# A change to a kernel

A Trainium2 kernel in raw Bass. Each change is traced through the code before it is run; then its result is given, and at the end why.

## The inputs

From the reference program:

~~~python
kernel_name = 'mk_perceiver_d1_seqx_r8_4dff60'
~~~

The reference program's inputs, by name, type and shape:

~~~text
x: float32 [64, 64, 128]
ctx_1024: float32 [64, 128, 128]
L0_xattn_Wq: float32 [128, 128]
L0_xattn_bq: float32 [128]
L0_xattn_Wk: float32 [128, 128]
L0_xattn_bk: float32 [128]
L0_xattn_Wv: float32 [128, 128]
L0_xattn_bv: float32 [128]
L0_xattn_Wo: float32 [128, 128]
L0_xattn_bo: float32 [128]
L0_xattn_gamma: float32 [128]
L0_xattn_beta: float32 [128]
L0_attn_Wq: float32 [128, 128]
L0_attn_bq: float32 [128]
L0_attn_Wk: float32 [128, 128]
L0_attn_bk: float32 [128]
L0_attn_Wv: float32 [128, 128]
L0_attn_bv: float32 [128]
L0_attn_Wo: float32 [128, 128]
L0_attn_bo: float32 [128]
L0_ffn_shared_w1: float32 [512, 128]
L0_ffn_shared_w2: float32 [128, 512]
L0_ffn_experts_w1: float32 [8, 512, 128]
L0_ffn_experts_w2: float32 [8, 128, 512]
L0_ffn_gate_w: float32 [8, 128]
~~~

## The kernel

This version passes the check below. Parts that the changes do not touch are left out, as marked.

~~~python
import numpy as np
import concourse.bass as bass
from concourse import mybir
from contextlib import ExitStack
F32 = mybir.dt.float32
F16 = mybir.dt.float16
BF16 = mybir.dt.bfloat16
U32 = mybir.dt.uint32
I32 = mybir.dt.int32
ALU = mybir.AluOpType
ACT = mybir.ActivationFunctionType
AX = mybir.AxisListType
B, S, SK, D = 64, 64, 128, 128
HEADS = 16
HD = D // HEADS
P = 128
EPS = 1e-5
E, HID = 8, 512
XSCALE = float(HD) ** -0.5
ASCALE = float(D) ** -0.5
MASKED = -1e30
CONSTS = 53
NT = B * S // P
HALVES = 16
PAIRS = 2
CB = 4
UNITS = 8
VW = 2 * HD + 1
NE = E + 1
CH = HID // P
RING = 4
FIRST = -3
HL = 2
ROWS_B = 2 * HL * HD
PAIR = HEADS // UNITS
GT = 4
FG = NT // GT
AHEAD = 3
EARLY = 2
BEFORE = 6
BT = 2
BR = BT * P
U_N = GT * P
BU = CH // 2
T = B * S
REGION = T + BR
ROW = D + 2
BLOCKS = -(-((2 * T + E * (BR - 1)) // BR) // 8) * 8
LB = 8
N0 = BEFORE * CH
N1 = N0 + BLOCKS * BU
NU = N1 + (FG - BEFORE) * CH
NOWHERE = 1 << 20
ROWS = ["xbq", "xbk", "xbv", "xbo", "abq", "abk", "abv", "abo", "gamma", "beta"]
MATS = ["xWq", "xWk", "xWv", "xWo", "aWq", "aWk", "aWv", "aWo"]
MISC = [("xnT", 0, 2, 0), ("lg", 0, 0, 0), ("qk", 0, -2, 1),
        ("v2", 1, -2, 0), ("s", 1, -2, 1),
        ("q", 2, 2, 0), ("oT", 2, -1, 1),
        ("ctxT", 3, 2, 0), ("y", 3, -1, 1),
        ("k", 4, 2, 0), ("rank", 4, 0, 0), ("pT", 4, -2, 1),
        ("v", 5, 1, 1), ("z", 5, -2, 0),
        ("x1T", 7, -1, 1)]
ONCE = ("lg", "rank")
GATE_STEPS = 9
PARTS = ((0, NT - 16), (NT - 16, NT - 8), (NT - 8, NT))
PART_AT = {HALVES - 5: 0, HALVES - 1: 1}
LAST = len(PARTS) - 1
LOOPED = 10
SENT = {HALVES - 5: (0, 0, 0, 0, 0, 0, 1, 1), HALVES - 4: (1,) * 8, HALVES - 3: (1,) * 8, HALVES - 2: (1,) * 8,
        HALVES - 1: (1, 1, 1, 1, 1, 1, 0, 0), HALVES: (2, 2, 2, 1, 0, 0, 3, 0), HALVES + 1: (0, 0, 3, 3, 0, 0, 0, 0)}
assert all(PARTS[part][1] <= 2 * (h - 3) and h >= LOOPED for h, part in PART_AT.items())
WEIGHTS_FROM = HALVES * 8 + 2
VALUES_AT = ((2,), (2,), (), (3, 2), (2,), (2,), (2,), (2,))
ON_POOL = (1, 4, 6)
WSCALE = 256.0
SLOT_OF = {n: s for n, s, _, _ in MISC}
def valid(h):
    return not isinstance(h, int) or 0 <= h < HALVES
def runs(name, h):
    return valid(h) and (name not in ONCE or isinstance(h, int) and h in PART_AT)
def need(eng, sem, value):
    if not isinstance(value, int) or value > 0:
        eng.wait_ge(sem, value)
def perceiver(nc, x, ctx, mats, rows, sw1, sw2, ew1, ew2, gate_w, out):
    es = ExitStack()
    with es:
        def sb(name, shape, dt=F32):
            return es.enter_context(nc.sbuf_tensor(name, shape, dt))
        def sem(name):
            return es.enter_context(nc.semaphore(name))
        attention = ExitStack()
        def asb(name, shape, dt=F32):
            return attention.enter_context(nc.sbuf_tensor(name, shape, dt))
        x_all = sb("x_all", [P, NT, D])
        x2T = sb("x2T", [P, HL, NT * P], F16)
        rows_of = sb("rows_of", [P, NT, 2, ROW])
        ident = sb("ident", [P, P])
        neg_ident = sb("neg_ident", [P, P], BF16)
        causal = sb("causal", [P, P])
        minus_half = sb("minus_half", [P, 2])
        eps2 = sb("eps2", [P, 2])
        scratch = sb("scratch", [P, 8])
        row_in = sb("row_in", [len(ROWS), D])
        vec = sb("vec", [P, len(ROWS) + E])
        bcast = sb("bcast", [P, 4, D])
        gate_in = sb("gate_in", [E, D])
        gateT = vec[:, len(ROWS):len(ROWS) + E]
        gate_hi = sb("gate_hi", [P, E], F16)
        gate_lo = sb("gate_lo", [P, E], F16)
        iota8 = sb("iota8", [P, E])
        before = sb("before", [P, P], F16)
        ones16 = sb("ones16", [P, P], F16)
        region = sb("region", [P, E])
        block_no = sb("block_no", [1, BLOCKS + 1])
        block_no_i = sb("block_no_i", [1, BLOCKS + 1], I32)
        fills = sb("fills", [1, T // BR])
        fills_i = sb("fills_i", [1, T // BR], I32)
        upto = sb("upto", [1, E, E])
        padding = sb("padding", [P, BT, ROW])
        wait_mark = sb("wait_mark", [P, 1])
        exp_mark = sb("exp_mark", [P, 1])
        w_in = sb("w_in", [P, 4, CH, P])
        W1_hi = sb("W1_hi", [P, NE * HID], F16)
        W1_lo = sb("W1_lo", [P, NE * HID], F16)
        W2_hi = sb("W2_hi", [P, NE * HID], F16)
        W2_lo = sb("W2_lo", [P, NE * HID], F16)
        lg = sb("lg", [P, NT, E])
        top = sb("top", [P, NT, 8])
        idx = sb("idx", [P, NT, 8], U32)
        idxf = sb("idxf", [P, NT, 2])
        gates = sb("gates", [P, NT, 2])
        second_exp = sb("second_exp", [P, NT])
        chosen = [sb(f"chosen{n}", [P, NT, E], F16) for n in range(2)]
        either = sb("either", [P, NT, E], F16)
        row_at = sb("row_at", [P, NT, E])
        row_pick = sb("row_pick", [P, NT, E])
        row_f = sb("row_f", [P, NT, 2])
        row_no = sb("row_no", [P, 2, NT], U32)
        per_tile = sb("per_tile", [P, len(PARTS), E], F16)
        load = sb("load", [1, E])
        fill = sb("fill", [1, E, T // BR])
        nblocks = sb("nblocks", [1, E])
        last_block = sb("last_block", [1, E])
        blocks_upto = sb("blocks_upto", [1, E, E])
        passed = sb("passed", [1, BLOCKS + 1, E])
        blocks_passed = sb("blocks_passed", [1, BLOCKS + 1, E])
        block_expert = sb("block_expert", [1, BLOCKS + 1])
        block_row = sb("block_row", [1, BLOCKS + 1])
        expert_first = sb("expert_first", [1, BLOCKS + 1])
        w_col = sb("w_col", [1, BLOCKS + 1], I32)
        row0 = sb("row0", [1, BLOCKS + 1], I32)
        pad0 = sb("pad0", [1, E], I32)
        mv = sb("mv", [P, 4, 2, 2])
        st = sb("st", [P, 4, 2, 6])
        rstd = sb("rstd", [P, 4, 2])
        vpe = sb("vpe", [P, 4, 2])
        x2n = sb("x2n", [P, 2, D])
        WT = asb("WT", [P, len(MATS), D])
        ctx_in = asb("ctx_in", [P, 2, CB, D])
        xn = asb("xn", [P, 2, D])
        xnT_sb = asb("xnT_sb", [P, 2 * P])
        cT = [asb(f"cT{r}", [P, CB * SK]) for r in range(2)]
        q_parts = asb("q_parts", [P, HL, CB * S], F16)
        k_parts = asb("k_parts", [P, HL, CB * SK], F16)
        Qs = [asb(f"Qs{r}", [P, HEADS, CB, S], F16) for r in range(2)]
        Ks = [asb(f"Ks{r}", [P, HEADS, SK], F16) for r in range(2)]
        V_hi = [asb(f"V_hi{r}", [P, PAIRS, HEADS, VW], F16) for r in range(2)]
        V_lo = [asb(f"V_lo{r}", [P, PAIRS, HEADS, VW], F16) for r in range(2)]
        m_bf = asb("m_bf", [P, 2 * UNITS, 4], BF16)
        p32 = asb("p32", [P, 2, 512])
        mat_in = p32[:, :, :].rearrange("p a (m d) -> p (a m) d", d=D)
        p_hi = asb("p_hi", [P, 4, 512], F16)
        p_lo = asb("p_lo", [P, 4, 512], F16)
        rden = asb("rden", [P, 2, 16])
        O_tok = asb("O_tok", [P, PAIRS, HEADS, HD])
        OT = asb("OT", [P, 2 * P])
        yb = asb("yb", [P, 2, D])
        yn = asb("yn", [P, 2, D])
        yg = asb("yg", [P, 2, D])
        xb = asb("xb", [P, 2, D])
        x1 = [asb(f"x1_{r}", [P, 2, D]) for r in range(2)]
        x1b = [asb(f"x1b_{r}", [P, 2, D]) for r in range(2)]
        x1n = asb("x1n", [P, 2, D])
        x1T_sb = asb("x1T_sb", [P, 2 * P])
        QT = asb("QT", [P, 2 * P])
        KT = asb("KT", [P, 2 * P])
        V2 = asb("V2", [P, 2, D])
        sm = asb("sm", [P, 2, P])
        smax = asb("smax", [P, 2])
        nbias = asb("nbias", [P, 2])
        rs = asb("rs", [P, 2])
        rrs = asb("rrs", [P, 2])
        P2 = asb("P2", [P, 2, P])
        P2T = asb("P2T", [P, 2 * P])
        attention.close()
        h32 = [sb(f"h32_{r}", [P, U_N]) for r in range(RING)]
        h_hi = [sb(f"h_hi{r}", [P, U_N], F16) for r in range(RING)]
        h_lo = [sb(f"h_lo{r}", [P, U_N], F16) for r in range(RING)]
        row_info = [sb(f"row_info{r}", [P, BT, 2]) for r in range(LB)]
        xT = [sb(f"xT{r}", [P, HL, BR], F16) for r in range(LB)]
        y_sb = [sb(f"y_sb{r}", [P, BT, D]) for r in range(RING)]
        yt = [sb(f"yt{g}", [P, 2, GT, D]) for g in range(FG)]
        listed = nc.dram_tensor("listed", (E * REGION + BR, ROW), F32).ap()
        results = nc.dram_tensor("results", (2 * T, D), F32).ap()
        q_rows = nc.dram_tensor("q_rows", (2, P, HL, CB * S), F16).ap()
        k_rows = nc.dram_tensor("k_rows", (2, HL, P, HL, CB * SK), F16).ap()
        bank = [es.enter_context(nc.psum_tensor(f"bank{n}", [P, 512], F32)) for n in range(8)]
        T_ps = bank[0:2]
        M_ps = bank[2:4]
        PV_ps = bank[4:6]
        X_ps = bank[6:8]
        XB = {n: X_ps[b] for n, _, _, b in MISC}
        W_ps = bank[2:6]
        G_ps = X_ps[0]
        U_ps = bank[0:4]
        Y_ps = bank[4:6]
        R_ps = X_ps[0]
        x_mats_in, a_mats_in = sem("x_mats_in"), sem("a_mats_in")
        rows_in, x_in, ctx_loaded = sem("rows_in"), sem("x_in"), sem("ctx_loaded")
        w_loaded = [sem(f"w_loaded{r}") for r in range(4)]
        gate_loaded, gate_split = sem("gate_loaded"), sem("gate_split")
        consts_pool = sem("consts_pool")
        setup_pe, setup_ev, setup_dve = sem("setup_pe"), sem("setup_ev"), sem("setup_dve")
        mm = {n: sem(f"mm_{n}") for n in SLOT_OF}
        ev = {n: sem(f"ev_{n}") for n in SLOT_OF}
        m_done, max_done = sem("m_done"), sem("max_done")
        t_done, exp_done = sem("t_done"), sem("exp_done")
        v_done, norm_done, norm_step = sem("v_done"), sem("norm_done"), sem("norm_step")
        p_hi_done, p_lo_dve, p_lo_pool = sem("p_hi_done"), sem("p_lo_dve"), sem("p_lo_pool")
        q_hi_ready, k_hi_ready, v_hi_ready = sem("q_hi_ready"), sem("k_hi_ready"), sem("v_hi_ready")
        q_written, k_written, stacked = sem("q_written"), sem("k_written"), sem("stacked")
        zeroed = sem("zeroed")
        LN = ["x", "y", "x1", "x2"]
        stat = {n: sem(f"stat_{n}") for n in LN}
        vpe_done = {n: sem(f"vpe_{n}") for n in LN}
        rstd_done = {n: sem(f"rstd_{n}") for n in LN}
        normed = {n: sem(f"normed_{n}") for n in LN}
        xb_done, yg_done, x1_done, x1b_done = sem("xb_done"), sem("yg_done"), sem("x1_done"), sem("x1b_done")
        x2_done = ev["z"]
        sm_max, nbias_done, p2_done, rrs_done = sem("sm_max"), sem("nbias_done"), sem("p2_done"), sem("rrs_done")
        x2_hi_done, x2T_in, rows_copied = sem("x2_hi_done"), sem("x2T_in"), sem("rows_copied")
        wt_pe, wt_hi, wt_lo = sem("wt_pe"), sem("wt_hi"), sem("wt_lo")
        top_done, gate_step, gate_exp = sem("top_done"), sem("gate_step"), sem("gate_exp")
        u_done, silu_done, hhi_done, hlo_done = sem("u_done"), sem("silu_done"), sem("hhi_done"), sem("hlo_done")
        d_done, y_done = sem("d_done"), sem("y_done")
        picked, placed, padded = sem("picked"), sem("placed"), sem("padded")
        table, tables_ready = sem("table"), sem("tables_ready")
        row_step, rows_full, block_seen = sem("row_step"), sem("rows_full"), sem("block_seen")
        listed_done = sem("listed_done")
        loaded = [sem(f"loaded{r}") for r in range(LB)]
        scattered = [sem(f"scattered{r}") for r in range(RING)]
        yt_loaded = [sem(f"yt_loaded{g}") for g in range(FG)]
        yt_summed, odd_summed, routed_added = sem("yt_summed"), sem("odd_summed"), sem("routed_added")
        stored = sem("stored")
        block = es.enter_context(nc.Block())
        x_v = x.rearrange("(t two) s d -> (two s) t d", two=2)
        out_v = out.rearrange("(t two) s d -> (two s) t d", two=2)
        ctx_v = ctx.rearrange("b k d -> k b d")
        def two_tiles(h):
            return slice(2 * h, 2 * h + 2) if isinstance(h, int) else bass.ds(h * 2, 2)
        def one_tile(h, t):
            return slice(2 * h + t, 2 * h + t + 1) if isinstance(h, int) else bass.ds(h * 2 + t, 1)
        def half_cols(h):
            return slice(2 * P * h, 2 * P * (h + 1)) if isinstance(h, int) else bass.ds(h * (2 * P), 2 * P)
        def most_steps(eng, step, setup):
            for h in range(FIRST, 4):
                if h == 0:
                    setup()
                step(h, h % 2)
            with eng.Fori(2, LOOPED // 2) as i:
                step(i * 2, 0)
                step(i * 2 + 1, 1)
            for h in range(LOOPED, HALVES + 2):
                step(h, h % 2)
        def beside(h):
            return PART_AT.get(h) if isinstance(h, int) else None
        def weights_at(h, s):
            n = h * UNITS + s - WEIGHTS_FROM if isinstance(h, int) else -1
            slots = (HALVES + 2) * UNITS - WEIGHTS_FROM
            twice = 2 * NE - slots
            if not 0 <= n < slots:
                return range(0)
            n2 = n - (slots - twice)
            return range(n, n + 1) if n2 < 0 else range(slots - twice + 2 * n2, slots - twice + 2 * n2 + 2)
        def low_of(h, s):
            if s in ON_POOL:
                return p_lo_pool, h * len(ON_POOL) + ON_POOL.index(s) + 1
            others = [n for n in range(UNITS) if n not in ON_POOL]
            return p_lo_dve, h * len(others) + others.index(s) + 1
        def low_part(eng, h, s):
            eng.wait_ge(p_hi_done, UNITS * h + s + 1)
            need(eng, v_done, UNITS * h + s - 3)
            eng.tensor_tensor(p_lo[:, s % 4, :], p32[:, s % 2, :], p_hi[:, s % 4, :],
                              ALU.subtract).then_inc(low_of(h, s)[0], 1)
        def bank_free(eng, name, h):
            at = [n for n, *_ in MISC].index(name)
            own = MISC[at][3]
            for back in list(range(at - 1, -1, -1)) + list(range(len(MISC) - 1, at, -1)):
                n, _, rel, b = MISC[back]
                hh = h + rel - (1 if back > at else 0)
                if b == own and runs(n, hh):
                    eng.wait_ge(ev[n], PART_AT[hh] + 1 if n in ONCE else (hh + 1) * (2 if n == "z" else 1))
                    return
        def one(n):
            return slice(n, n + 1) if isinstance(n, int) else bass.ds(n, 1)
        @block.sync
        def _(sp):
            def load_mats(first, loaded_sem):
                for n in range(first, first + 4):
                    sp.dma_start(mat_in[:, n, :], mats[n]).then_inc(loaded_sem, 16)
            def load_x(h):
                tiles = two_tiles(h)
                need(sp, x_in, 16 * h)
                sp.dma_start(x_all[:, tiles, :], x_v[:, tiles, :]).then_inc(x_in, 16)
            def write_parts(h, r):
                sp.wait_ge(ev["q"], h + 1)
                sp.dma_start(q_rows[r], q_parts[:, :, :]).then_inc(q_written, 16)
                sp.wait_ge(ev["k"], h + 1)
                for part in range(HL):
                    sp.dma_start(k_rows[r, part],
                                 k_parts[:, part:part + 1, :].broadcast_to([P, HL, CB * SK])).then_inc(k_written, 16)
            def stack(h, r):
                sp.wait_ge(q_written, 16 * h + 16)
                sp.wait_ge(k_written, 32 * h + 32)
                need(sp, t_done, UNITS * (h - 1))
                if not isinstance(h, int) or h < 2:
                    sp.wait_ge(zeroed, 2)
                q_from = q_rows[r].rearrange("(h i) l (b q) -> b (i l) h q", i=HD, b=CB)
# ... lines 329 to 334 left out
            def load_ctx(h, r):
                batches = slice(CB * h, CB * h + CB) if isinstance(h, int) else bass.ds(h * CB, CB)
                need(sp, mm["ctxT"], h - 1)
                need(sp, ctx_loaded, 16 * h)
                sp.dma_start(ctx_in[:, r, :, :],
                             ctx_v[:, batches, :]).then_inc(ctx_loaded, 16)
            def x2_rows(h):
                sp.wait_ge(rows_full, h + 1)
                need(sp, x2T_in, 32 * h)
                need(sp, rows_copied, 16 * h)
                for t in range(2 * h, 2 * h + 2):
                    sp.dma_start_transpose(x2T[:, :, t * P:t * P + P], rows_of[:, t, 0, 0:D].bitcast(F16)).then_inc(x2T_in, 16)
                sp.dma_start(rows_of[:, 2 * h:2 * h + 2, 1, 0:D],
                             rows_of[:, 2 * h:2 * h + 2, 0, 0:D]).then_inc(rows_copied, 16)
            def load_weight(n):
                e = n // 2
                w = ((ew1, ew2)[n % 2][e] if e < E else (sw1, sw2)[n % 2])
                need(sp, wt_pe, n - 3)
                sp.dma_start(w_in[:, n % 4, :, :],
                             w.rearrange("(c p) d -> p c d", p=P) if n % 2 == 0 else w.rearrange("d (c h) -> d c h", h=P)
                             ).then_inc(w_loaded[n % 4], 16)
            def turn(h, r):
                if valid(h + 2):
                    load_x(h + 2)
                if valid(h + 1):
                    load_ctx(h + 1, 1 - r)
                write_parts(h, r)
                if valid(h - 5):
                    x2_rows(h - 5)
                stack(h, r)
# ... lines 365 to 369 left out
            load_x(1)
            for h in range(HALVES):
                turn(h, h % 2)
            for n in range(4):
                load_weight(n)
            for h in range(HALVES - 2, HALVES + 3):
                for slot in range(UNITS):
                    if slot == 3:
# ... lines 378 to 389 left out
            sp.wait_ge(padded, 16 * (E + 1))
            sp.wait_ge(listed_done, 16 * 2 * NT)
            def fetch(i):
                for b in range(LB):
                    need(sp, scattered[b % RING], i * (32 * LB // RING) + 32 * (b // RING - 1))
                    if i > 0:
                        sp.wait_ge(u_done, i * (LB * BU) + N0 + (b + 1 - LB) * BU)
                    first = sp.value_load(row0[0:1, one(i * LB + b)], min_val=0, max_val=E * REGION)
                    sp.dma_start_transpose(xT[b][:, :, :], listed[bass.ds(first, BR), 0:D].bitcast(F16)).then_inc(loaded[b], 16)
                    sp.dma_start(row_info[b][:, :, :], listed[bass.ds(first, BR), D:ROW].rearrange("(a p) d -> p a d", p=P)
                                 ).then_inc(loaded[b], 16)
# ... lines 401 to 416 left out
        def _(pool):
# ... lines 418 to 430 left out
            def root(n, h):
                i = LN.index(n)
                pool.wait_ge(stat[n], h * 4 + 4)
                need(pool, normed[n], h * 2)
                pool.tensor_tensor(vpe[:, i, :], mv[:, i, :, 1], eps2[:, :], ALU.add).then_inc(vpe_done[n], 1)
                pool.wait_ge(vpe_done[n], h + 1)
                pool.tensor_tensor(rstd[:, i, :], vpe[:, i, :], minus_half[:, :], ALU.pow).then_inc(rstd_done[n], 1)
            def send(part, m):
                t0, t1 = PARTS[part]
                n, t = m // (t1 - t0), t0 + m % (t1 - t0)
                if m == 0:
                    pool.wait_ge(rows_copied, 16 * (t1 // 2))
                if t == t0:
                    pool.wait_ge(placed, 2 * part + 1 + n)
                pool.indirect_dma_start(out=listed[:, :], out_offset=bass.IndirectOffsetOnAxis(ap=row_no[:, n, t:t + 1], axis=0),
                                        in_=rows_of[:, t, n, :], in_offset=None).then_inc(listed_done, 16)
            sends = iter([(part, m) for part, (t0, t1) in enumerate(PARTS) for m in range(2 * (t1 - t0))])
            def send_next():
                send(*next(sends))
            def step(h, r):
                for s in range(UNITS):
                    for m in range(SENT[h][s] if isinstance(h, int) and h in SENT else 0):
                        send_next()
                    back, hb = (s - 1) % UNITS, h if s else h - 1
# ... lines 455 to 480 left out
            def setup():
# ... lines 482 to 495 left out
                for n in range(2):
                    pool.iota(rows_of[:, :, n, D:D + 1].bitcast(I32), pattern=[[P, NT], [0, 1]], base=n * T,
                              channel_multiplier=1).then_inc(consts_pool, 1)
                pool.wait_ge(consts_pool, CONSTS - 4)
# ... lines 500 to 506 left out
            most_steps(pool, step, setup)
            step(HALVES + 2, 0)
            for _ in range(2 * NT - sum(map(sum, SENT.values()))):
                send_next()
            def scatter(i):
                for b in range(LB):
                    pool.wait_ge(y_done, i * LB + BEFORE + b + 1)
                    need(pool, block_seen, i * LB + b)
                    pool.tensor_tensor(wait_mark[:, :], eps2[:, 0:1], eps2[:, 0:1], ALU.add).then_inc(block_seen, 1)
                    for t in range(BT):
                        pool.indirect_dma_start(out=results[:, :],
                                                out_offset=bass.IndirectOffsetOnAxis(ap=row_info[b][:, t, 0:1].bitcast(U32), axis=0),
                                                in_=y_sb[b % RING][:, t, :], in_offset=None,
                                                bounds_check=2 * T - 1, oob_is_err=False).then_inc(scattered[b % RING], 16)
# ... lines 521 to 528 left out
        def _(act):
# ... lines 530 to 538 left out
            def setup():
                act.wait_ge(setup_pe, 3)
                act.activation(WT[:, 4:8, :], T_ps[0][:, :], ACT.Copy).then_inc(setup_ev, 1)
                act.wait_ge(setup_pe, 4)
                act.activation(bcast[:, :, :], T_ps[1][:, :], ACT.Copy).then_inc(setup_ev, 1)
            def col(name):
                n = ROWS.index(name)
                return vec[:, n:n + 1]
            def weights_hi(n):
                act.wait_ge(wt_pe, n + 1)
                dst = (W1_hi, W2_hi)[n % 2]
                act.activation(dst[:, n // 2 * HID:n // 2 * HID + HID], W_ps[n % 4][:, :], ACT.Copy, scale=WSCALE).then_inc(wt_hi, 1)
            def second_weight(part):
                tiles = slice(*PARTS[part])
                act.wait_ge(gate_step, GATE_STEPS * part + 1)
                act.activation(second_exp[:, tiles], gates[:, tiles, 0], ACT.Exp).then_inc(gate_exp, 1)
            def evacuate(name, h, dst, src, func=ACT.Copy, **kw):
                act.wait_ge(mm[name], h + 1)
                act.activation(dst, src, func, **kw).then_inc(ev[name], 1)
            def step(h, r):
                f, a, b, c, d = h + 2, h + 1, h - 1, h - 2, h - 3
                for s in range(UNITS):
# ... lines 561 to 615 left out
                    if s == 7 and valid(b):
                        need(act, mm["v2"], b)
                        evacuate("x1T", b, x1T_sb[:, :], XB["x1T"][:, 0:2 * P])
                    if beside(h) is not None and s == 2:
                        second_weight(beside(h))
                    for n in weights_at(h, s):
                        weights_hi(n)
            def unit(n, k):
                act.wait_ge(u_done, n + 1)
                need(act, hlo_done, n - RING + 1)
                act.activation(h32[k % RING][:, :], U_ps[k % RING][:, :], ACT.Silu, scale=1.0 / WSCALE).then_inc(silu_done, 1)
                act.wait_ge(silu_done, n + 1)
                need(act, d_done, n - RING + 1)
                act.activation(h_hi[k % RING][:, :], h32[k % RING][:, :], ACT.Copy).then_inc(hhi_done, 1)
            def routed(i, end):
                for b in range(LB):
                    for q in range(BU):
                        unit(i * (LB * BU) + N0 + b * BU + q, b * BU + q)
            most_steps(act, step, setup)
            for n in range(EARLY * CH):
                unit(n, n)
            step(HALVES + 2, 0)
            second_weight(LAST)
            for n in range(EARLY * CH, N0):
# ... lines 640 to 647 left out
        def _(dve):
# ... lines 649 to 652 left out
            def setup():
                dve.wait_ge(consts_pool, CONSTS)
                dve.wait_ge(setup_ev, 2)
                dve.tensor_scalar(gate_hi[:, :], gateT, WSCALE, None, ALU.mult).then_inc(gate_split, 1)
                dve.wait_ge(gate_split, 1)
                dve.scalar_tensor_tensor(gate_lo[:, :], gateT, WSCALE, gate_hi[:, :], ALU.mult, ALU.subtract).then_inc(gate_split, 1)
                dve.wait_ge(setup_ev, 4)
                dve.wait_ge(setup_pe, 5)
                dve.tensor_tensor(bcast[:, 0:2, :], bcast[:, 0:2, :],
                                  PV_ps[0][:, 0:2 * D].rearrange("p (n d) -> p n d", d=D), ALU.add).then_inc(setup_dve, 1)
                dve.tensor_copy(WT[:, MATS.index("aWv"), :], PV_ps[0][:, 2 * D:3 * D]).then_inc(setup_dve, 1)
            def statistics(n, h, src):
                i = LN.index(n)
                need(dve, normed[n], h * 2)
                dve.memset(scratch[:, 2 * i:2 * i + 1], 0.0)
                for t in range(2):
                    dve.bn_stats(st[:, i, t, :], src[:, t, :]).then_inc(stat[n], 1)
                dve.wait_ge(stat[n], h * 4 + 2)
                dve.memset(scratch[:, 2 * i + 1:2 * i + 2], 0.0)
                for t in range(2):
                    dve.bn_aggr(mv[:, i, t, :], st[:, i, t, :]).then_inc(stat[n], 1)
            def normalise(n, h, src, dst):
                i = LN.index(n)
                dve.wait_ge(rstd_done[n], h + 1)
                dve.wait_ge(stat[n], h * 4 + 4)
                for t in range(2):
                    dve.tensor_scalar(dst[:, t, :], src[:, t, :], mv[:, i, t, 0:1], rstd[:, i, t:t + 1],
                                      ALU.subtract, ALU.mult).then_inc(normed[n], 1)
            def weights_lo(n):
                dve.wait_ge(wt_hi, n + 1)
                part = slice(n // 2 * HID, n // 2 * HID + HID)
                dve.scalar_tensor_tensor((W1_lo, W2_lo)[n % 2][:, part], W_ps[n % 4][:, :], WSCALE, (W1_hi, W2_hi)[n % 2][:, part],
                                         ALU.mult, ALU.subtract).then_inc(wt_lo, 1)
            def route(part, stage):
                t0, t1 = PARTS[part]
                nt = t1 - t0
                tiles = slice(t0, t1)
# ... lines 690 to 727 left out
                if stage == 5:
# ... lines 729 to 731 left out
                    if part == LAST:
                        dve.tensor_copy(load[:, :], R_ps[0:1, NT * E:NT * E + E]).then_inc(table, 1)
                    dve.wait_ge(ev["rank"], part + 1)
                    for n in range(2):
# ... lines 736 to 742 left out
            def normalise_tile(h, p):
                dve.wait_ge(v_done, UNITS * h + UNITS)
                need(dve, norm_done, h * 2 + p)
                pv = PV_ps[p][:, 0:HEADS * VW].rearrange("p (n w) -> p n w", w=VW)
                dve.reciprocal(rden[:, p, :], pv[:, :, 2 * HD]).then_inc(norm_step, 1)
                dve.wait_ge(norm_step, h * 2 + p + 1)
                need(dve, mm["oT"], h)
                for o in range(2):
                    rows_ = slice(S * o, S * o + S)
                    last = dve.tensor_tensor(O_tok[rows_, p, :, :], pv[rows_, :, HD * o:HD * o + HD],
                                             rden[rows_, p, :].unsqueeze(2).broadcast_to([S, HEADS, HD]), ALU.mult)
                last.then_inc(norm_done, 1)
            def step(h, r):
                f, a, b, c, d = h + 2, h + 1, h - 1, h - 2, h - 3
                for s in range(UNITS):
# ... lines 758 to 766 left out
                    back, hb = (s - 1) % UNITS, h if s else h - 1
                    if back not in ON_POOL and valid(hb):
                        low_part(dve, hb, back)
                    if s == 1 and valid(c):
# ... lines 771 to 839 left out
                    if s == 7 and valid(c):
                        dve.wait_ge(x2_done, 2 * c + 2)
                        statistics("x2", c, x_all[:, two_tiles(c), :])
                    if beside(h) is not None and s < 6:
                        route(beside(h), s)
                    for n in weights_at(h, s):
                        weights_lo(n)
            def unit(n, k):
                dve.wait_ge(hhi_done, n + 1)
                need(dve, d_done, n - RING + 1)
                dve.tensor_tensor(h_lo[k % RING][:, :], h32[k % RING][:, :], h_hi[k % RING][:, :],
                                  ALU.subtract).then_inc(hlo_done, 1)
            def block_out(i, b):
                dve.wait_ge(d_done, i * (LB * BU) + N0 + b * BU + BU)
                need(dve, scattered[b % RING], i * (32 * LB // RING) + 32 * (b // RING))
                for t in range(BT):
                    last = dve.tensor_scalar(y_sb[b % RING][:, t, :], Y_ps[b % 2][:, t * D:t * D + D],
                                             row_info[b][:, t, 1:2], None, ALU.mult)
                last.then_inc(y_done, 1)
            def shared_out(g):
                dve.wait_ge(d_done, (g + 1) * CH if g < BEFORE else N1 + (g - BEFORE + 1) * CH)
                tiles = x_all[:, g * GT:g * GT + GT, :]
                dve.scalar_tensor_tensor(tiles, Y_ps[g % 2][:, :].rearrange("p (t d) -> p t d", d=D), 1.0 / WSCALE, tiles,
                                         ALU.mult, ALU.add).then_inc(y_done, 1)
            def routed_in(g):
                buf = yt[g]
                if g % 2 == 0:
                    dve.wait_ge(yt_summed, g // 2 + 1)
                else:
                    dve.wait_ge(yt_loaded[g], 32)
                    dve.tensor_tensor(buf[:, 0, :, :], buf[:, 0, :, :], buf[:, 1, :, :], ALU.add).then_inc(odd_summed, 1)
                    dve.wait_ge(odd_summed, g // 2 + 1)
                dve.wait_ge(y_done, g + 1 + (BLOCKS if g >= BEFORE else 0))
                tiles = x_all[:, g * GT:g * GT + GT, :]
                dve.tensor_tensor(tiles, tiles, buf[:, 0, :, :], ALU.add).then_inc(routed_added, 1)
            def routed(i, first, end):
                for b in range(LB):
                    for q in range(BU):
                        unit(i * (LB * BU) + N0 + b * BU + q, b * BU + q)
                        if q == BU - 1:
                            if first and b == 0:
                                shared_out(BEFORE - 1)
                            else:
                                block_out(i if b else i - 1, (b - 1) % LB)
            def shared_before(first, end):
                for n in range(first, end):
                    unit(n, n)
                    if n % CH == 1 and n > 1:
                        shared_out(n // CH - 1)
            most_steps(dve, step, setup)
            shared_before(0, EARLY * CH)
            step(HALVES + 2, 0)
            for stage in range(6):
                route(LAST, stage)
# ... lines 894 to 940 left out
        def _(pe):
# ... lines 942 to 973 left out
            def W(name):
                return WT[:, MATS.index(name), :]
            def shared_bank(name, h, ring):
                x = XB[name]
# ... lines 978 to 1031 left out
            def logits(part):
                for t in range(*PARTS[part]):
                    for n, (xx, g) in enumerate(((0, gate_hi), (0, gate_lo), (1, gate_hi))):
                        last = pe.matmul(G_ps[:, t * E:t * E + E], x2T[:, xx, t * P:t * P + P], g[:, :],
                                         start=(n == 0), stop=(n == 2))
                last.then_inc(mm["lg"], 1)
            def ranks(part):
                t0, t1 = PARTS[part]
                pe.wait_ge(picked, 2 * part + 2)
                pe.matmul(R_ps[:, t0 * E:t1 * E], before[:, :], either[:, t0:t1, :].rearrange("p t e -> p (t e)"),
# ... lines 1042 to 1049 left out
                if part == LAST:
                    for n in range(len(PARTS)):
                        last = pe.matmul(R_ps[:, NT * E:NT * E + E], ones16[:, :], per_tile[:, n, :],
                                         start=(n == 0), stop=(n == LAST))
                last.then_inc(mm["rank"], 1)
            def weights(n):
                pe.wait_ge(w_loaded[n % 4], 16 * (n // 4 + 1))
                need(pe, wt_lo, n - 3)
                if n < 4:
                    pe.wait_ge(max_done, UNITS * HALVES)
                    pe.wait_ge(norm_done, PAIRS * HALVES)
                for c in range(CH):
                    last = pe.transpose(W_ps[n % 4][:, c * P:c * P + P], w_in[:, n % 4, c, :], ident[:, :])
                last.then_inc(wt_pe, 1)
            def step(h, r):
                for s in range(UNITS):
# ... lines 1066 to 1092 left out
                    for back in VALUES_AT[s]:
                        hv, sv = (h, s - back) if s >= back else (h - 1, s - back + UNITS)
                        if not valid(hv):
                            continue
                        rv = r if s >= back else 1 - r
# ... lines 1098 to 1109 left out
                    for name, slot, rel, _ in MISC:
                        if slot == s and runs(name, h + rel):
                            bank_free(pe, name, h)
                            if name == "lg":
                                pe.wait_ge(gate_split, 2)
                                pe.wait_ge(x2T_in, 16 * PARTS[PART_AT[h]][1])
                                logits(PART_AT[h])
                            elif name == "rank":
                                ranks(PART_AT[h])
                            else:
                                shared_bank(name, h + rel, 1 - r if rel % 2 else r)
                    for n in weights_at(h, s):
                        weights(n)
            def up(n, k, w, xx, width):
                need(pe, silu_done, n - RING + 1)
                for c in range(U_N // width):
                    for m, (ww, part) in enumerate(((W1_hi, 0), (W1_hi, 1), (W1_lo, 0))):
                        last = pe.matmul(U_ps[k % RING][:, c * width:c * width + width], ww[:, w(c)], xx[part],
                                         start=(m == 0), stop=(m == 2))
                last.then_inc(u_done, 1)
            def down(n, k, w, y, width, first, end):
                pe.wait_ge(hhi_done, n + 1)
                pe.wait_ge(hlo_done, n + 1)
                chunks, tiles = U_N // width, width // P
                for c in range(chunks):
                    for t in range(tiles):
                        cols = slice(c * width + t * P, c * width + t * P + P)
                        for m, (hh, ww) in enumerate(((h_hi, W2_hi), (h_hi, W2_lo), (h_lo, W2_hi))):
                            last = pe.matmul(y[:, t * D:t * D + D], hh[k % RING][:, cols], ww[:, w(c)],
                                             start=(first and c == 0 and t == 0 and m == 0),
                                             stop=(end and c == chunks - 1 and t == tiles - 1 and m == 2))
                last.then_inc(d_done, 1)
            def shared_up(n):
                g, c = (n // CH) if n < N0 else BEFORE + (n - N1) // CH, n % CH
                tokens = slice(g * GT * P, (g + 1) * GT * P)
                up(n, n, lambda _: slice(E * HID + c * P, E * HID + c * P + P), (x2T[:, 0, tokens], x2T[:, 1, tokens]), U_N)
            def shared_down(n):
                g, c = (n // CH) if n < N0 else BEFORE + (n - N1) // CH, n % CH
                if c == 0:
                    need(pe, y_done, g - 1 + (BLOCKS if n >= N1 else 0))
                down(n, n, lambda _: slice(E * HID + c * P, E * HID + c * P + P), Y_ps[g % 2], U_N, c == 0, c == CH - 1)
            def weights_of(j):
                return pe.value_load(w_col[0:1, one(j)], min_val=0, max_val=E * HID)
            def routed_up(i, b, q, col):
                if q == 0:
                    pe.wait_ge(loaded[b % LB], (i + b // LB) * 32 + 32)
                up(i * (LB * BU) + N0 + b * BU + q, b * BU + q, lambda c: bass.ds(col + (q * BU + c) * P, P),
                   (xT[b % LB][:, 0, :], xT[b % LB][:, 1, :]), BR)
            def routed_down(i, b, q, col):
                if q == 0:
                    pe.wait_ge(y_done, i * LB + BEFORE + b - 1)
                down(i * (LB * BU) + N0 + b * BU + q, b * BU + q, lambda c: bass.ds(col + (q * BU + c) * P, P),
                     Y_ps[b % 2], BR, q == 0, q == BU - 1)
            def routed(i, end):
                for m in range(LB * BU):
                    b, q = (m + AHEAD) // BU, (m + AHEAD) % BU
                    if q == 0 and not (end and b >= LB):
                        col[i * LB + b] = weights_of(i * LB + b)
                    if end and b >= LB:
                        shared_up(N1 + m + AHEAD - LB * BU)
                    else:
                        routed_up(i, b, q, col[i * LB + b])
                    routed_down(i, m // BU, m % BU, col[i * LB + m // BU])
            def shared_before(first, end):
                for n in range(first, end):
                    m = n + AHEAD - N0
                    if m < 0:
                        shared_up(n + AHEAD)
                    else:
                        if m == 0:
                            pe.wait_ge(tables_ready, 2)
                        if m % BU == 0:
                            col[m // BU] = weights_of(m // BU)
                        routed_up(0, m // BU, m % BU, col[m // BU])
                    shared_down(n)
            col = {}
            most_steps(pe, step, setup)
            pe.wait_ge(exp_done, UNITS * HALVES)
            pe.wait_ge(wt_lo, 2 * NE)
            for n in range(AHEAD):
                shared_up(n)
            shared_before(0, EARLY * CH)
            step(HALVES + 2, 0)
            pe.wait_ge(x2T_in, 32 * HALVES)
            for name in ("x1T", "z"):
                pe.wait_ge(ev[name], HALVES)
            logits(LAST)
            ranks(LAST)
# ... lines 1198 to 1200 left out
            for n in range(N1, NU):
                if n + AHEAD < NU:
                    shared_up(n + AHEAD)
                shared_down(n)
    return nc
_NAMES = {"xWq": "L0_xattn_Wq", "xWk": "L0_xattn_Wk", "xWv": "L0_xattn_Wv", "xWo": "L0_xattn_Wo",
          "aWq": "L0_attn_Wq", "aWk": "L0_attn_Wk", "aWv": "L0_attn_Wv", "aWo": "L0_attn_Wo",
# ... lines 1208 to 1210 left out
def kernel(**inputs):
# ... lines 1212 to 1215 left out
    for name, a in inputs.items():
        a = np.ascontiguousarray(a)
        arrays["in_" + name] = a
        aps[name] = nc.dram_tensor("in_" + name, a.shape, mybir.dt.from_np(a.dtype), kind="ExternalInput").ap()
    out = nc.dram_tensor("out_0", (B, S, D), F32, kind="ExternalOutput").ap()
# ... lines 1221 to 1223 left out
    r = run_bass_kernel_spmd(nc, [arrays], core_ids=[0])
    return r.results[0]["out_0"]
~~~

## The check

Each version is built for the chip and then run in the instruction-level simulator with its race detector on. The run must end, and the outputs must be finite and agree with the reference within bounds. A version can fail by a data race, a semaphore race, a deadlock, NaN or inf, wrong values, a read of memory that it has not written, or a refusal by the build. The simulator fills memory that was never written with NaN and refuses most reads of bytes that still belong to an earlier tile.

## Change 1, to the kernel above

~~~diff
--- before.py
+++ after.py
@@ -62,12 +62,13 @@
         ("x1T", 7, -1, 1)]
 ONCE = ("lg", "rank")
 GATE_STEPS = 9
-PARTS = ((0, NT - 16), (NT - 16, NT - 8), (NT - 8, NT))
-PART_AT = {HALVES - 5: 0, HALVES - 1: 1}
+PARTS = ((0, NT - 16), (NT - 16, NT - 8), (NT - 8, NT - 4), (NT - 4, NT))
+PART_AT = {HALVES - 5: 0, HALVES - 1: 1, HALVES + 1: 2}
 LAST = len(PARTS) - 1
 LOOPED = 10
 SENT = {HALVES - 5: (0, 0, 0, 0, 0, 0, 1, 1), HALVES - 4: (1,) * 8, HALVES - 3: (1,) * 8, HALVES - 2: (1,) * 8,
-        HALVES - 1: (1, 1, 1, 1, 1, 1, 0, 0), HALVES: (2, 2, 2, 1, 0, 0, 3, 0), HALVES + 1: (0, 0, 3, 3, 0, 0, 0, 0)}
+        HALVES - 1: (1, 1, 1, 1, 1, 1, 0, 0), HALVES: (2, 2, 2, 1, 1, 1, 3, 1), HALVES + 1: (1, 1, 1, 0, 0, 0, 2, 1),
+        HALVES + 2: (0, 5, 0, 0, 0, 0, 0, 0)}
 assert all(PARTS[part][1] <= 2 * (h - 3) and h >= LOOPED for h, part in PART_AT.items())
 WEIGHTS_FROM = HALVES * 8 + 2
 VALUES_AT = ((2,), (2,), (), (3, 2), (2,), (2,), (2,), (2,))
~~~

### Trace

1. The hunks.
 - `PARTS`: with NT = 64·64/128 = 32 it goes from (0,16),(16,24),(24,32) to (0,16),(16,24),(24,28),(28,32). `LAST` becomes 3, and `per_tile` gains one [P, E] F16 row (16 bytes).
 - `PART_AT`: gains 17: 2 beside 11: 0 and 15: 1. It steers `beside`, `runs`, `bank_free`, `logits`, `ranks`, `route` and `second_weight`, hence bank `X_ps[0]` and the semaphores `mm`/`ev` of lg and rank, `picked`, `placed`, `gate_step`.
 - `SENT`: rows 16 and 17 change and row 18 appears. It steers the Pool scatters to `listed`.

2. Does the module-level assert stop the import? Part 2 at h = 17 needs 28 <= 2·(17−3) = 28 and 17 >= 10. Both hold, so the build goes on.

3. Are the send counts right? Row 11 gives 2, rows 12 to 14 give 24, row 15 gives 6: 32, exactly part 0. Row 16 gives 2+2+2+1+1+1+3+1 = 13 and row 17's slots 0 to 2 give 3: 16, exactly part 1. Row 17's slots 6 and 7 give 3 and row 18's slot 1 gives 5: 8, exactly part 2. The closing loop issues 64 − 56 = 8 for part 3. `sends` is neither exhausted early nor left over. `step(HALVES + 2, 0)` on Pool does consume row 18.

4. What does Pool need for part 2? At h = 17, s = 6, m = 0: `rows_copied` >= 16·14 = 224, from `x2_rows(0..13)`, and `placed` >= 2·2+1 = 5. Parts 0 and 1 supply 4 at most under the `2 * part + 1 + n` numbering, so the fifth must come from part 2's routing on the Vector queue. Its increments lie in the left-out part of `route`.

5. Who routes part 2? In the Vector `step`, `if beside(h) is not None and s < 6: route(beside(h), s)`. `beside(17)` is `PART_AT.get(17)` = 2, with no validity test, so stages 0 to 5 of part 2 are issued at h = 17, s = 0 to 5. The ScalarE `second_weight(2)` is likewise issued at s = 2 and waits for `gate_step` >= 19.

6. Who computes logits and ranks for part 2? The TensorE step issues them under `if slot == s and runs(name, h + rel)`, with rel = 0 for both. `runs` begins with `valid(h)`, and `valid(17)` is `0 <= 17 < 16`, which is false. So `runs("lg", 17)` and `runs("rank", 17)` are both False, although 17 is in `PART_AT`. For h = 11 and 15 the test is true, which is why the older entries work. The trailing code issues only `logits(LAST)` and `ranks(LAST)`, now part 3. `logits(2)` and `ranks(2)` are never issued anywhere in the printed TensorE stream.

7. Could the Vector queue still get past part 2? Most of `route` is left out, but stage 5 prints `dve.wait_ge(ev["rank"], part + 1)`, for part 2 a wait for 3. Increments of `mm["rank"]` are one per `ranks` call: parts 0 and 1 give 2. The third can come only from `ranks(3)`, whose evacuation must follow it. Whichever engine evacuates, a third rank result does not exist before that call.

8. Can `ranks(3)` happen first? It stands after `pe.wait_ge(wt_lo, 2 * NE)`, which is 18, and after step 18. WEIGHTS_FROM = 130, slots = 14, twice = 4. At h = 17, n = 6 + s; s = 4 covers 10 and 11, s = 5 covers 12 and 13, s = 6 covers 14 and 15, s = 7 covers 16 and 17. On the Vector queue `route(2, 5)` precedes `weights_lo` in slot 5, so `wt_lo` stands at 12 at best while it waits. TensorE at h = 17, s = 7 reaches `weights(16)`, which needs `wt_lo` >= 13, and stops. Even without that, `ranks(3)` waits for `picked` >= 8, while the third part brings it only to 6. The cycle is closed.

9. Might something earlier in `route(2, 0..4)` fail otherwise? Stage 0 must consume part 2's logits; those waits are left out. If it waits for the third lg result, the queue stops at s = 0 with `wt_lo` at 6, and `logits(3)` sits behind the same `wt_lo` >= 18. That is the same hang, only earlier. An unguarded read of the bank is not shown.

10. Space and operands: 16 more bytes in `per_tile`, no new operand kinds; the `load` sum over `len(PARTS)` follows the constant. Nothing there fails.

11. Forecast: the Vector queue stops inside part 2's routing at h = 17, waiting for a rank (or lg) result that TensorE never issues because `valid(17)` is false. TensorE then stops on `wt_lo`, and Pool on `placed` >= 5. This is certain on every schedule, so a deadlock is expected.

Verdict before the run: it deadlocks (chance of passing: 3 in 100).

### Result

The version deadlocked.

~~~text
DeadlockException: Deadlock detected!
simulate(): machine quiescent with 13 timeline(s) still parked — deadlock:
  Core 0: DVE waits for PE, PE waits for DVE.
  The program has branches, so an instruction said to be still to come may never run.
  Core 0: DVE is stuck at I-6473 (TensorScalarPtr, kernel.py:695): mm_lg (Sem116) is 2 and must be >= 3. PE I-10805 (Matmult, kernel.py:1036) would add 1, but comes 196 instructions after I-10581, where PE is stuck.
  Core 0: PE is stuck at I-10581 (EventSemaphore, just before kernel.py:1026): ev_s (Sem134) is 15 and must be >= 16. DVE I-6483 (TensorTensor, kernel.py:774) would add 1, but comes 7 instructions after I-6473, where DVE is stuck.
  Core 0: SP is stuck at I-627 (EventSema
~~~

## Trying a fix

Step 6 found it; step 9 foresaw the early stop. DVE's `mm_lg` 2 of 3 is the missing `logits(2)`; PE's `ev_s` 15 of 16 follows. The SP line is cut. `runs` must admit h = 17 for `ONCE` names, for `bank_free` as well as the issue loop.

~~~diff
--- before.py
+++ after.py
@@ -79,5 +79,5 @@
     return not isinstance(h, int) or 0 <= h < HALVES
 def runs(name, h):
-    return valid(h) and (name not in ONCE or isinstance(h, int) and h in PART_AT)
+    return isinstance(h, int) and h in PART_AT if name in ONCE else valid(h)
 def need(eng, sem, value):
     if not isinstance(value, int) or value > 0:
~~~

`logits(2)` now follows 30 counts of `ev["z"]`; `v2` waits for the third `ev["lg"]`, and `z` for the third `ev["rank"]`. Both PE calls precede their slot's `weights`, so `wt_lo` closes no cycle. `logits(2)` needs `x2T_in` 448, the same distance in steps as part 1. Left-out code in `ranks`, `route` and the SP slots may assume three parts; that is the remaining risk, though their visible counts follow `part`. Chance of passing: 85 in 100.

The patched version passed the check.

The run confirms that part 2's routing now gets its logits and ranks, and that the check is met; the patched version was not run on a chip. The patch cures the fault and keeps all of the change, including its sends. The waits that `bank_free` now places before `v2` and `z` guard the shared bank and are needed. The forecast's worry about left-out lines did not come true here. No other printed place needs mending.

## Why change 1 failed

The rule comes from the code: a wait needs its increment in some in-order stream. No printed TensorE call outside the step issues `logits` or `ranks` for any part but `LAST`, so here the producer's test must admit every step at which the consumer's `beside` does. The original kernel has the same `runs`, protected because its `PART_AT` keys, 11 and 15, are valid halves. A chip runs the same in-order streams and waits, so it would hang as well (not run).

The trace in hindsight. The forecast of a deadlock was right, and step 6 decided it.

Step 11, "TensorE then stops on `wt_lo`", is false: PE stops at `ev_s`, because DVE is already held in slot 0. Its "Pool on `placed` >= 5" is not borne out either way: the printed message ends before any Pool line. Step 8's stop at `weights(16)` assumed that DVE reached stage 5. Its arithmetic (12 available, 13 needed) holds, but that point is not reached.

Step 9 left open whether the lg wait comes first; the message settles that it does. Steps 4, 7 and 8 rested partly on left-out lines for the `placed`, rank and `picked` increments. The patched version passed, so no fault in those lines showed.

To carry over. When a schedule table gains an entry outside the old index range, evaluate every predicate that reads it, on producer and consumer engines alike. A range test on the producer's side only leaves a wait with no increment, unless another call that does not depend on that wait supplies it.
